# A change to a kernel

A Trainium2 kernel in raw Bass. Each change is traced through the code before it is run; then its result is given, and at the end why.

## The inputs

From the reference program:

~~~python
kernel_name = 'mk_metaformer_d2_conv_nhwc128_02ee6d'
~~~

The reference program's inputs, by name, type and shape:

~~~text
x: float32 [1, 256, 256, 128]
L0_conv_ln_scale: float32 [128]
L0_conv_ln_bias: float32 [128]
L0_conv_Wq: float32 [128, 128]
L0_conv_Wk: float32 [128, 128]
L0_conv_Wv: float32 [128, 128]
L0_conv_Wb: float32 [128, 4]
L0_conv_Wg: float32 [128, 128]
L0_conv_Wo: float32 [128, 128]
L0_ffn_W: float32 [128, 128]
L0_ffn_V: float32 [128, 128]
L0_ffn_gamma: float32 [128]
L0_ffn_beta: float32 [128]
L1_conv_ln_w: float32 [128]
L1_conv_ln_b: float32 [128]
L1_conv_W1: float32 [256, 256]
L1_conv_b1: float32 [256]
L1_conv_W2: float32 [64, 64]
L1_conv_b2: float32 [64]
L1_conv_W3: float32 [4, 4]
L1_conv_b3: float32 [4]
L1_conv_We: float32 [128, 128]
L1_conv_be: float32 [128]
L1_ffn_router_w: float32 [128, 8]
L1_ffn_router_b: float32 [8]
L1_ffn_expert_w: float32 [8, 128, 128]
L1_ffn_expert_b: float32 [8, 128]
~~~

## The kernel

This version passes the check below. Parts that the changes do not touch are left out, as marked.

~~~python
from contextlib import ExitStack
import numpy as np
import concourse.bass as bass
from concourse import mybir
F32 = mybir.dt.float32
F32R = mybir.dt.float32r
I32 = mybir.dt.int32
ACT = mybir.ActivationFunctionType
ALU = mybir.AluOpType
AX = mybir.AxisListType
P = 128
ROWS = 256
COLS = 256
TOK = ROWS * COLS
NT = COLS // P
HEADS, DH = 4, 32
EXPERTS = 8
EPS_LN, EPS_LNC, EPS_BN = 1e-5, 1e-6, 1e-5
TWICE_MUL, TWICE_ADD = 1.0 + EPS_LN, EPS_LN * EPS_LNC
SEG = 64
WARM = 16
LANES = TOK // SEG
G = 2
BATCH = G * P
NB = LANES // BATCH
STEPS = WARM + SEG
BLK = 16
NBLK = SEG // BLK
TOL = 2.0 ** -20
def need(engine, sem, rows, per=1):
    if isinstance(rows, int):
        if rows > 0:
            engine.wait_ge(sem, min(rows, ROWS) * per)
    else:
        engine.wait_ge(sem, rows * per if per > 1 else rows)
def settle(engine, passed):
    engine.sem_inc(passed, 1)
def inside(row, count=ROWS):
    return not isinstance(row, int) or 0 <= row < count
def pipeline(engine, body, first, last, loop_from, loop_to, unroll):
    for k in range(first, loop_from):
        body(k, k % unroll)
    with engine.Fori(0, (loop_to - loop_from) // unroll) as turn:
        for u in range(unroll):
            body(turn * unroll + (loop_from + u), (loop_from + u) % unroll)
    for k in range(loop_to, last):
        body(k, k % unroll)
QR = 4
QT = QR * NT
def norm_pass(nc, io, zt_d, bias_d):
    ctx = ExitStack()
    with ctx:
        def sb(name, shape, dt=F32):
            return ctx.enter_context(nc.sbuf_tensor(name, shape, dt))
        def sem(name):
            return ctx.enter_context(nc.semaphore(name))
        ident = sb("ident0", [P, P])
# ... lines 58 to 68 left out
        psT = [ctx.enter_context(nc.psum_tensor(f"psT0_{i}", [P, 2, 512], F32)) for i in range(2)]
        psB = [ctx.enter_context(nc.psum_tensor(f"psB0_{i}", [P, 512], F32)) for i in range(2)]
        w_in, setup, passed_pool, passed_dve = sem("w_in0"), sem("setup0"), sem("passed_pool0"), sem("passed_dve0")
# ... lines 72 to 81 left out
        def upto(engine, s, n, per=1):
            need(engine, s, min(n, N0) if isinstance(n, int) else n, per)
        block = ctx.enter_context(nc.Block())
        @block.sync
        def _(sp):
            for dst, src in ((ident[:], io["ident"]), (wb[:], io["WbPad"]), (ln_cols[:], io["ln_cols"])):
                sp.dma_start(dst, src).then_inc(w_in, 16)
            def body(m, u):
                if inside(m + 3, N0):
                    upto(sp, xh_s, m)
                    sp.dma_start(x_t[(u + 3) % 4][:], x_v[m + 3]).then_inc(x_in[(u + 3) % 4], 16)
                if inside(m, N0):
                    upto(sp, zt_s, m + 1)
                    sp.dma_start(zt_v[m], zt[u % 2][:]).then_inc(zt_out[u % 2], 16)
                    upto(sp, b_s, m + 1)
                    for r in range(QR):
                        sp.dma_start(b_v[m, r], bias[u % 2][DH * r:DH * r + HEADS, :]).then_inc(b_out[u % 2], 16)
            pipeline(sp, body, FIRST - 1, LAST, LOOP0, LOOP1, U)
            for u in range(2):
                sp.wait_ge(zt_out[u], 16 * N0 // 2)
                sp.wait_ge(b_out[u], 16 * QR * N0 // 2)
        @block.gpsimd
        def _(pool):
            pool.memset(mhalf[:], -0.5).then_inc(setup, 1)
            pool.wait_ge(setup, 1)
            def body(m, u):
                b = u % 2
                if inside(m + 2, N0):
                    upto(pool, mv_s, m + 3)
                    upto(pool, rs_s, m + 2)
                    settle(pool, passed_pool)
                    pool.tensor_scalar(v[:], mv[b][:, :, 1], TWICE_MUL, TWICE_ADD, ALU.mult, ALU.add).then_inc(v_s, 1)
                    upto(pool, v_s, m + 3)
                    upto(pool, xh_s, m + 1)
                    pool.tensor_tensor(rs[b][:], v[:], mhalf[:], ALU.pow).then_inc(rs_s, 1)
            pipeline(pool, body, FIRST, LAST, LOOP0, LOOP1, U)
        @block.vector
        def _(dve):
            def body(m, u):
                b, q = u % 2, (u + 2) % 4
                if inside(m + 2, N0):
                    dve.wait_ge(x_in[q], (m + 2 - q) * 4 + 16)
                    upto(dve, mv_s, m + 2)
                    for t in range(QT):
                        last = dve.bn_stats(stat[:, t, :], x_t[q][:, t, :])
                    last.then_inc(stat_s, 1)
                if inside(m, N0):
                    upto(dve, b_mm, m + 1)
                    upto(dve, b_out[b], m - b, 16 * QR // 2)
                    dve.tensor_scalar(bias[b][:], psB[b][:, 0:COLS], -1.0, None, ALU.mult).then_inc(b_s, 1)
                if inside(m + 2, N0):
                    upto(dve, stat_s, m + 3)
                    upto(dve, v_s, m + 1)
                    upto(dve, xh_s, m + 1)
                    settle(dve, passed_dve)
                    for t in range(QT):
                        last = dve.bn_aggr(mv[b][:, t, :], stat[:, t, :])
                    last.then_inc(mv_s, 1)
                    upto(dve, rs_s, m + 3)
                    upto(dve, mv_s, m + 3)
                    upto(dve, tr_mm, m + 1)
                    for t in range(QT):
                        last = dve.tensor_scalar(xh[b][:, t, :], x_t[q][:, t, :], mv[b][:, t, 0:1], rs[b][:, t:t + 1],
                                                 ALU.subtract, ALU.mult)
                    last.then_inc(xh_s, 1)
            pipeline(dve, body, FIRST, LAST, LOOP0, LOOP1, U)
        @block.scalar
        def _(act):
            act.wait_ge(w_in, 48)
            def body(m, u):
                a = (u + 1) % 2
                if inside(m + 1, N0):
                    upto(act, tr_mm, m + 2)
                    upto(act, zt_out[a], m + 1 - a, 8)
                    upto(act, b_mm, m)
                    for i in range(2):
                        last = act.activation(zt[a][:, i * 512:(i + 1) * 512], psT[a][:, i, :], ACT.Identity,
                                              bias=ln_cols[:, 1:2], scale=ln_cols[:, 0:1])
                    last.then_inc(zt_s, 1)
            pipeline(act, body, FIRST, LAST, LOOP0, LOOP1, U)
        @block.tensor
        def _(pe):
            pe.wait_ge(w_in, 48)
            def body(m, u):
                a = (u + 1) % 2
                if inside(m + 1, N0):
                    upto(pe, xh_s, m + 2)
                    upto(pe, zt_s, m)
                    for t in range(QT):
                        last = pe.transpose(psT[a][:, t // 4, (t % 4) * P:(t % 4 + 1) * P], xh[a][:, t, :], ident[:])
                    last.then_inc(tr_mm, 1)
                if inside(m, N0):
                    upto(pe, zt_s, m + 1)
                    upto(pe, b_s, m - 1)
                    for r in range(QR):
                        last = pe.matmul(psB[u % 2][DH * r:DH * (r + 1), 0:COLS], wb[:],
                                         zt[u % 2][:, r * COLS:(r + 1) * COLS], start=True, stop=True)
                    last.then_inc(b_mm, 1)
            pipeline(pe, body, FIRST, LAST, LOOP0, LOOP1, U)
def attention_pass(nc, io, zt_d, bias_d, t1_d, wx_d, bn_sb):
    ctx = ExitStack()
    with ctx:
        def sb(name, shape, dt=F32):
            return ctx.enter_context(nc.sbuf_tensor(name, shape, dt))
        def ps(name, shape):
            return ctx.enter_context(nc.psum_tensor(name, shape, F32))
        def sem(name):
            return ctx.enter_context(nc.semaphore(name))
        w_s = sb("w_s", [P, 4, P])
        wo_s = sb("wo_s", [P, P])
        wt_s = sb("wt_s", [P, P])
        ident = sb("ident", [P, P])
        half = sb("half", [P, DH])
        mhalf = sb("mhalf", [P, NT])
# ... lines 196 to 222 left out
        psT = [ps(f"psT{i}", [P, 512]) for i in range(2)]
# ... lines 224 to 226 left out
        w_in, setup_d, pad_out, passed_pool, passed_dve = (
            sem(n) for n in ("w_in", "setup_d", "pad_out", "passed_pool", "passed_dve"))
# ... lines 229 to 244 left out
        UNITS = 4
        block = ctx.enter_context(nc.Block())
        @block.sync
        def _(sp):
            loads = [(w_s[:, i, :], io[n]) for i, n in enumerate(("Wq", "Wk", "Wv", "Wg"))]
            loads += [(wo_s[:], io["Wo"]), (wt_s[:], io["WT"]), (ident[:], io["ident"])]
            loads += [(bias[:, t], bias_d[t * P:(t + 1) * P]) for t in range(NT)]
            for dst, src in loads:
                sp.dma_start(dst, src).then_inc(w_in, 16)
            sp.wait_ge(setup_d, 3)
            sp.dma_start(wx_d[:, 0:WARM], pad[:]).then_inc(pad_out, 16)
            def body(k, u):
                if inside(k + 3):
                    need(sp, vg_mm, k)
                    sp.dma_start(zT[(u + 3) % 4][:], z_v[k + 3]).then_inc(z_in[(u + 3) % 4], 16)
                if inside(k + 1):
                    need(sp, t1_s, k - 2)
                    sp.dma_start(x_t[(u + 1) % 4][:], x_v[k + 1]).then_inc(x_in[(u + 1) % 4], 16)
                if inside(k - 3):
                    need(sp, wx_s, k - 2)
                    sp.dma_start(wx_v[k - 3], wx[(u - 3) % 2][:]).then_inc(wx_out[(u - 3) % 2], 16)
                if inside(k - 2):
                    need(sp, t1_s, k - 1)
                    sp.dma_start(t1_v[k - 2], t1[u % 2][:]).then_inc(t1_out[u % 2], 16)
            pipeline(sp, body, FIRST - 2, LAST, LOOP0, LOOP1, U)
            sp.wait_ge(pad_out, 16)
            for u in range(2):
                sp.wait_ge(t1_out[u], 16 * ROWS // 2)
                sp.wait_ge(wx_out[u], 16 * ROWS // 2)
        @block.gpsimd
        def _(pool):
            pool.memset(mhalf[:], -0.5).then_inc(setup_d, 1)
            pool.memset(half[:], 0.5).then_inc(setup_d, 1)
            pool.memset(pad[:], 0.0).then_inc(setup_d, 1)
            pool.wait_ge(setup_d, 3)
            def body(k, u):
                a, b = (u + 1) % 2, u % 2
                if inside(k - 1):
                    need(pool, rtotal_s, k)
                    need(pool, rt_mm, k - 2)
                    pool.tensor_tensor(
                        spread[a][:].rearrange("p t (h d) -> p (t h) d", h=HEADS),
                        rtotal[a][:].unsqueeze(2).to_broadcast([P, NT * HEADS, DH]),
                        half[:].unsqueeze(1).to_broadcast([P, NT * HEADS, DH]), ALU.mult).then_inc(spread_s, 1)
                if inside(k - 2):
                    need(pool, mv2_s, k - 1)
                    need(pool, rs2_s, k - 3)
                    settle(pool, passed_pool)
                    pool.tensor_scalar(v2[b][:], mv2[b][:, :, 1], 1.0, EPS_LN, ALU.mult, ALU.add).then_inc(v2_s, 1)
                    need(pool, v2_s, k - 1)
                    need(pool, yh_s, k - 3)
                    pool.tensor_tensor(rs2[b][:], v2[b][:], mhalf[:], ALU.pow).then_inc(rs2_s, 1)
            pipeline(pool, body, FIRST, LAST, LOOP0, LOOP1, U)
        @block.vector
        def _(dve):
            dve.wait_ge(w_in, 9 * 16)
            def body(k, u):
# ... lines 302 to 354 left out
                if inside(k - 1):
# ... lines 356 to 361 left out
                    need(dve, out_mm, k - 2)
                    dve.tensor_tensor(og[a][:], gated[a][:], psO[:, COLS:2 * COLS], ALU.mult).then_inc(og_s, 1)
            pipeline(dve, body, FIRST, LAST, LOOP0, LOOP1, U)
            dve.wait_ge(wstat_s, ROWS)
            dve.bn_aggr(bn_sb[:, 0:2], wx_stat[:].rearrange("p r s -> p (r s)")).then_inc(wstat_s, 1)
        @block.scalar
        def _(act):
            def body(k, u):
                a, b = (u + 1) % 2, u % 2
                if inside(k):
                    for n in range(UNITS):
                        act.wait_ge(score_s, k * UNITS + n + 1)
                        need(act, tr_mm, k - 1, UNITS)
                        need(act, rtotal_s, k - 1)
                        for t in range(NT):
                            last = act.activation(prob[b][:, t, n, :], score[b][:, t, n, :], ACT.Exp,
                                                  bias=least[b][:, t, n:n + 1], scale=-1.0,
                                                  accum_out=total[b][:, t * HEADS + n:t * HEADS + n + 1])
                        last.then_inc(prob_s, 1)
                if inside(k + 1):
                    need(act, qk_mm, k + 2)
                    need(act, s_mm, k, UNITS)
                    act.activation(qT[a][:], psQK[:, 0:COLS], ACT.Identity, scale=-(DH ** -0.5))
                    act.activation(kT[a][:], psQK[:, COLS:2 * COLS], ACT.Identity).then_inc(qk_s, 1)
                if inside(k):
                    need(act, vg_mm, k + 1)
                    need(act, pv_mm, k - 1)
                    need(act, gated_s, k - 1)
                    act.activation(vv[b][:].rearrange("p t c -> p (t c)"), psVG[:, 0:COLS], ACT.Identity)
                    act.activation(th[b][:], psVG[:, COLS:2 * COLS], ACT.Tanh, scale=0.5).then_inc(vg_s, 1)
                if inside(k - 2):
                    need(act, yT_mm, k - 1)
                    need(act, wx_mm, k - 3)
                    act.activation(yT[b][:], psM[:, 0:COLS], ACT.Identity).then_inc(yT_s, 1)
                    need(act, wx_mm, k - 1)
                    need(act, wstat_s, k - 3)
                    need(act, wx_out[b], k - 2 - b, 8)
                    act.activation(wx[b][:], psM[:, COLS:2 * COLS], ACT.Identity).then_inc(wx_s, 1)
            pipeline(act, body, FIRST, LAST, LOOP0, LOOP1, U)
        @block.tensor
        def _(pe):
            pe.wait_ge(w_in, 9 * 16)
            def body(k, u):
# ... lines 405 to 433 left out
                if inside(k + 1):
# ... lines 435 to 437 left out
                    pe.matmul(psQK[:, 0:COLS], w_s[:, 0, :], zT[q][:], start=True, stop=True)
                    pe.matmul(psQK[:, COLS:2 * COLS], w_s[:, 1, :], zT[q][:], start=True, stop=True).then_inc(qk_mm, 1)
                if inside(k):
                    need(pe, vg_s, k)
                    for j in range(NT):
                        pe.matmul(psVG[:, j * P:(j + 1) * P], zT[u % 4][:, j * P:(j + 1) * P], w_s[:, 2, :],
                                  start=True, stop=True)
                    pe.matmul(psVG[:, COLS:2 * COLS], w_s[:, 3, :], zT[u % 4][:], start=True, stop=True).then_inc(vg_mm, 1)
                if inside(k - 1):
                    need(pe, probT_s, k, UNITS)
# ... lines 448 to 462 left out
                        last = pe.transpose(psO[:, COLS + t * P:COLS + (t + 1) * P], spread[a][:, t, :], ident[:])
                    last.then_inc(rt_mm, 1)
                if inside(k - 2):
                    need(pe, yT_s, k - 1)
                    pe.matmul(psM[:, COLS:2 * COLS], wt_s[:], yT[b][:], start=True, stop=True).then_inc(wx_mm, 1)
            pipeline(pe, body, FIRST, LAST, LOOP0, LOOP1, U)
def recurrence_pass(nc, io, t1_d, wx_d, t2_d, bn_sb):
    ctx = ExitStack()
    with ctx:
        def sb(name, shape, dt=F32):
            return ctx.enter_context(nc.sbuf_tensor(name, shape, dt))
        def ps(name, shape):
            return ctx.enter_context(nc.psum_tensor(name, shape, F32))
        def sem(name):
            return ctx.enter_context(nc.semaphore(name))
        vt_s = sb("vt_s", [P, P])
        ident = sb("ident_r", [P, P])
# ... lines 480 to 486 left out
        wxb = [sb(f"wxb{i}", [P, WARM + BATCH * SEG]) for i in range(2)]
        y = [sb(f"y{g}", [P, BLK, P]) for g in range(G)]
        pre = [sb(f"pre{g}", [P, 2, P]) for g in range(G)]
        t1b = [[sb(f"t1b{g}{i}", [P, BLK, P]) for i in range(2)] for g in range(G)]
        warm_mask = sb("warm_mask", [P, LANES])
        end_mask = sb("end_mask", [P, 1])
        starts = sb("starts", [P, LANES])
        ends = sb("ends", [P, 1 + LANES])
        guess = [sb(f"guess{g}", [P, P]) for g in range(G)]
        off = sb("off", [P, LANES])
        off2 = sb("off2", [P, LANES])
        off_max = sb("off_max", [P, 1])
        off_bad = sb("off_bad", [P, 1])
        ones = sb("ones_r", [P, 1])
        again = sb("again", [1, 1], I32)
        psY = [ps(f"psY{g}", [P, 512]) for g in range(G)]
        psT = [[ps(f"psT{g}{i}", [P, 4, P]) for i in range(2)] for g in range(G)]
        psF = ps("psF", [P, 512])
        c_in, c_ready, bn_c, bn_p = sem("c_in"), sem("c_ready"), sem("bn_c"), sem("bn_p")
        wx_in = [sem(f"wx_in{i}") for i in range(2)]
        wx_free = sem("wx_free")
        mm = [sem(f"mm{g}") for g in range(G)]
        pre_s = [sem(f"pre_s{g}") for g in range(G)]
        y_s = [sem(f"y_s{g}") for g in range(G)]
        guess_s = [sem(f"guess_s{g}") for g in range(G)]
        start_s = [sem(f"start_s{g}") for g in range(G)]
        begin_s = [sem(f"begin_s{g}") for g in range(G)]
        end_s = sem("end_s")
        tr = [sem(f"tr{g}") for g in range(G)]
        t2_s = [sem(f"t2_s{g}") for g in range(G)]
        t1_in = [[sem(f"t1_in{g}{i}") for i in range(2)] for g in range(G)]
        t2_out = [[sem(f"t2_out{g}{i}") for i in range(2)] for g in range(G)]
        off_s, bad_s, sum_mm, again_s, seen = sem("off_s"), sem("bad_s"), sem("sum_mm"), sem("again_s"), sem("seen")
        passed_r = {e: sem("passed_" + e + "2") for e in ("sp", "act", "pe", "dve")}
        CREDIT_OUT, CREDIT_T2 = 16, 2
        t1_v = t1_d.rearrange("(b g p k s) c -> b g k p s c", g=G, p=P, k=NBLK, s=BLK)
        t2_v = t2_d.rearrange("(b g p k s) c -> b g k p s c", g=G, p=P, k=NBLK, s=BLK)
        block = ctx.enter_context(nc.Block())
        def passes(engine, one_pass, passed):
            with engine.register("n_pass") as n_pass, engine.register("go_on") as go_on:
                engine.reg_mov(n_pass, 0)
                engine.reg_mov(go_on, 1)
                with engine.While(lambda: go_on):
                    n = engine.snap(n_pass)
                    one_pass(n)
                    engine.wait_ge(again_s, n + 1)
                    settle(engine, passed)
                    engine.reg_load(go_on, again[0:1, 0:1])
                    engine.drain().then_inc(seen, 1)
                    engine.reg_add(n_pass, n_pass, 1)
        @block.sync
        def _(sp):
            for dst, src in ((vt_s[:], io["VT"]), (ident[:], io["ident"]), (gb[:], io["bn_cols"])):
                sp.dma_start(dst, src).then_inc(c_in, 16)
            for g in range(G):
                for i in range(2):
                    sp.nop().then_inc(t2_out[g][i], CREDIT_OUT)
            def one_pass(n):
                def load_t1(b, k, g):
                    sp.wait_ge(t2_out[g][k % 2], (n * NB + b) * (8 * NBLK) + (k // 2) * 16 + CREDIT_OUT)
                    sp.dma_start(t1b[g][k % 2][:], t1_v[b, g, k]).then_inc(t1_in[g][k % 2], 16)
                with sp.Fori(0, NB // 2) as pair:
                    for i in range(2):
                        b = pair * 2 + i
                        sp.wait_ge(wx_free, n * NB + b + 1)
                        sp.dma_start(wxb[i][:], wx_d[:, bass.ds(b * (BATCH * SEG), WARM + BATCH * SEG)]
                                     ).then_inc(wx_in[i], 16)
                        for k in range(2):
                            for g in range(G):
                                load_t1(b, k, g)
                        for k in range(NBLK):
                            for g in range(G):
                                sp.wait_ge(t2_s[g], ((n * NB + b) * NBLK + (k + 1)) * 4 + CREDIT_T2)
                                sp.dma_start(t2_v[b, g, k], t1b[g][k % 2][:]).then_inc(t2_out[g][k % 2], 16)
                            if k + 2 < NBLK:
                                for g in range(G):
                                    load_t1(b, k + 2, g)
                for g in range(G):
                    for i in range(2):
                        sp.wait_ge(t2_out[g][i], (n + 1) * (NB * NBLK * 8) + CREDIT_OUT)
            passes(sp, one_pass, passed_r["sp"])
        @block.gpsimd
        def _(pool):
            pool.memset(mhalf[:], -0.5).then_inc(bn_p, 1)
            pool.tensor_scalar(var_e[:], bn_sb[:, 1:2], 1.0, EPS_BN, ALU.mult, ALU.add).then_inc(bn_p, 1)
            pool.wait_ge(bn_p, 2)
            pool.tensor_tensor(rstd[:], var_e[:], mhalf[:], ALU.pow).then_inc(bn_p, 1)
        @block.vector
        def _(dve):
            dve.nop().then_inc(wx_free, 2)
            for g in range(G):
                dve.nop().then_inc(t2_s[g], CREDIT_T2)
            dve.memset(ones[:], 1.0)
            dve.memset(warm_mask[:], 1.0).then_inc(bn_c, 1)
            dve.memset(end_mask[:], 0.0)
            dve.memset(ends[:], 0.0).then_inc(bn_c, 1)
# ... lines 583 to 588 left out
            dve.wait_ge(bn_p, 3)
            dve.tensor_tensor(bn_a[:], gb[:, 0:1], rstd[:], ALU.mult).then_inc(bn_c, 1)
            dve.wait_ge(bn_c, 4)
            dve.tensor_tensor(am[:], bn_a[:], bn_sb[:, 0:1], ALU.mult).then_inc(bn_c, 1)
            dve.wait_ge(bn_c, 5)
            dve.tensor_tensor(bn_b[:], gb[:, 1:2], am[:], ALU.subtract).then_inc(c_ready, 1)
            dve.wait_ge(c_ready, 1)
            def one_pass(n):
                with dve.Fori(0, NB // 2) as pair:
                    for i in range(2):
# ... lines 599 to 601 left out
                        wv = wxb[i][:]
                        dve.wait_ge(wx_in[i], n * (NB // 2 * 16) + pair * 16 + 16)
                        def step(s, j, g, now):
                            dve.wait_ge(mm[g], base + now + 1)
                            dve.scalar_tensor_tensor(
                                pre[g][:, j % 2, :],
                                wv[:, bass.ds(s + g * P * SEG, P, SEG)] if not isinstance(s, int)
                                else wv[:, s + g * P * SEG:s + g * P * SEG + (P - 1) * SEG + 1:SEG],
                                bn_a[:, 0:1], psY[g][:, 0:P], ALU.mult, ALU.add).then_inc(pre_s[g], 1)
                        for j in range(WARM):
                            for g in range(G):
                                step(j, j, g, j)
                        for g in range(G):
                            lanes = bass.ds(b * BATCH + g * P, P)
                            dve.wait_ge(y_s[g], base + WARM)
                            dve.tensor_tensor(guess[g][:], y[g][:, BLK - 1, :], warm_mask[:, lanes],
                                              ALU.mult).then_inc(guess_s[g], 1)
                        for g in range(G):
                            lanes = bass.ds(b * BATCH + g * P, P)
                            dve.wait_ge(guess_s[g], nb + 1)
                            dve.scalar_tensor_tensor(starts[:, lanes], ends[:, lanes], end_mask[:, 0:1], guess[g][:],
                                                     ALU.mult, ALU.add).then_inc(start_s[g], 1)
                        for g in range(G):
                            lanes = bass.ds(b * BATCH + g * P, P)
                            dve.wait_ge(start_s[g], nb + 1)
                            dve.tensor_scalar(y[g][:, BLK - 1, :], starts[:, lanes], 1.0, None,
                                              ALU.mult).then_inc(begin_s[g], 1)
                        with dve.Fori(0, NBLK // 2) as k2:
                            for ki in range(2):
                                k = k2 * 2 + ki
                                for g in range(G):
                                    dve.wait_ge(t1_in[g][ki], nb * (8 * NBLK) + k2 * 16 + 16)
                                for j in range(BLK):
                                    for g in range(G):
                                        step(k * BLK + (WARM + j), j, g, k * BLK + (WARM + j))
                                    if j % 4 == 1 and j > 4:
                                        add_states(nb, k, ki, (j - 5) // 4)
                                add_states(nb, k, ki, 3)
                        for g in range(G):
                            dve.wait_ge(y_s[g], base + STEPS)
                            last = dve.tensor_scalar(ends[:, bass.ds(b * BATCH + g * P + 1, P)], y[g][:, BLK - 1, :], 1.0,
                                                     None, ALU.mult)
                        last.then_inc(wx_free, 1)
                dve.wait_ge(wx_free, (n + 1) * NB + 2)
                dve.tensor_tensor(off[:], starts[:], ends[:, 0:LANES], ALU.subtract).then_inc(off_s, 1)
                dve.wait_ge(off_s, n * 3 + 1)
                dve.tensor_tensor(off2[:], off[:], off[:], ALU.mult).then_inc(off_s, 1)
                dve.wait_ge(off_s, n * 3 + 2)
                dve.tensor_reduce(off_max[:], off2[:], AX.X, ALU.max).then_inc(off_s, 1)
                dve.wait_ge(off_s, n * 3 + 3)
                dve.tensor_scalar(off_bad[:], off_max[:], TOL * TOL, None, ALU.is_gt).then_inc(bad_s, 1)
                dve.memset(warm_mask[:], 0.0)
                dve.memset(end_mask[:], 1.0)
                dve.wait_ge(sum_mm, n + 1)
                dve.tensor_copy(again[0:1, 0:1], psF[0:1, 0:1]).then_inc(again_s, 1)
                dve.wait_ge(seen, n * 4 + 3)
            def add_states(nb, k, ki, quad):
                for g in range(G):
                    dve.wait_ge(tr[g], (nb * NBLK + k) * 4 + quad + 1)
                    part = t1b[g][ki][:, 4 * quad:4 * quad + 4, :]
                    dve.tensor_tensor(part, psT[g][quad % 2][:], part, ALU.add).then_inc(t2_s[g], 1)
            passes(dve, one_pass, passed_r["dve"])
        @block.scalar
        def _(act):
            act.wait_ge(c_ready, 1)
            def one_pass(n):
                with act.Fori(0, NB) as b:
                    base = (n * NB + b) * STEPS
                    with act.Fori(0, STEPS, BLK) as s0:
                        for j in range(BLK):
                            for g in range(G):
                                act.wait_ge(pre_s[g], base + s0 + (j + 1))
                                act.activation(y[g][:, j, :], pre[g][:, j % 2, :], ACT.Sigmoid,
                                               bias=bn_b[:, 0:1]).then_inc(y_s[g], 1)
            passes(act, one_pass, passed_r["act"])
        @block.tensor
        def _(pe):
            pe.wait_ge(c_in, 48)
            pe.wait_ge(bn_c, 3)
            def one_pass(n):
                with pe.Fori(0, NB) as b:
                    nb = n * NB + b
                    base = nb * STEPS
                    def step(j, g):
                        pe.matmul(psY[g][:, 0:P], vt_s[:], y[g][:, (j - 1) % BLK, :], start=True,
                                  stop=True).then_inc(mm[g], 1)
                    def transposes(k, quad):
                        for g in range(G):
                            pe.wait_ge(t2_s[g], (nb * NBLK + k) * 4 + quad + 1)
                            for q in range(4):
                                last = pe.transpose(psT[g][quad % 2][:, q, :], y[g][:, 4 * quad + q, :], ident[:])
                            last.then_inc(tr[g], 1)
                    pe.wait_ge(wx_free, nb + 2)
                    for j in range(WARM):
                        for g in range(G):
                            if j:
                                pe.wait_ge(y_s[g], base + j)
                            step(j, g)
                    with pe.Fori(0, NBLK) as k:
                        for j in range(BLK):
                            for g in range(G):
                                if j == 0:
                                    pe.wait_ge(begin_s[g], nb + 1)
                                pe.wait_ge(y_s[g], base + k * BLK + (WARM + j))
                                step(j, g)
                            if j % 4 == 0 and j:
                                transposes(k, j // 4 - 1)
                        for g in range(G):
                            pe.wait_ge(y_s[g], base + k * BLK + (WARM + BLK))
                        transposes(k, 3)
                pe.wait_ge(bad_s, n + 1)
                pe.matmul(psF[0:1, 0:1], off_bad[:], ones[:], start=True, stop=True).then_inc(sum_mm, 1)
            passes(pe, one_pass, passed_r["pe"])
HALVES = 2
WID = 4
TILES = HALVES * WID
NM = ROWS // WID
FOLDED = 4
ROUTE, GAP = 15, 8
SUMS = 3
FX = 16
def mixer_pass(nc, io, t2_d, out_d):
    ctx = ExitStack()
    with ctx:
        def sb(name, shape, dt=F32):
            return ctx.enter_context(nc.sbuf_tensor(name, shape, dt))
        def ps(name, shape):
            return ctx.enter_context(nc.psum_tensor(name, shape, F32))
        def sem(name):
            return ctx.enter_context(nc.semaphore(name))
        ident = sb("ident_m", [P, P])
        ln_w, ln_b, be = sb("ln_w", [P, P]), sb("ln_b", [P, P]), sb("be", [P, P])
# ... lines 734 to 786 left out
        gateTl = [sb(f"gateTl{u}", [TILES * EXPERTS, P], F32R) for u in range(2)]
        acc = [sb(f"acc{u}", [P, TILES, P]) for u in range(2)]
        scaled = [sb(f"scaled{h}", [P, TILES // 2, EXPERTS // 2, P]) for h in range(HALVES)]
        psC = ps("psC", [P, 2, 512])
        psD = ps("psD", [P, 2, 512])
        psE = [ps(f"psE{i}", [P, 2, 512]) for i in range(2)]
        w_in, fold, fold_v = sem("w_in3"), sem("fold3"), sem("fold_v3")
        t2_in = [sem(f"t2_in{u}") for u in range(4)]
        statc_s, mvc_s, nmc_s, vc_s, rsc_s, bsc_s, t2e_s, xc_s, xw_s, xb_s, ug_s = (
            sem(n) for n in ("statc_s", "mvc_s", "nmc_s", "vc_s", "rsc_s", "bsc_s", "t2e_s", "xc_s", "xw_s", "xb_s",
                             "ug_s"))
        mix_mm, mT_s, we_mm, t3_s = sem("mix_mm"), sem("mT_s"), sem("we_mm"), sem("t3_s")
        state_s, mve_s, nme_s, ve_s, rse_s, bse_s, xe_s, xeT_mm, xh_s, xl_s = (
            sem(n) for n in ("state_s", "mve_s", "nme_s", "ve_s", "rse_s", "bse_s", "xe_s", "xeT_mm", "xh_sm", "xl_s"))
        route_mm, logit_s, route_s, th_s, gateT_mm, gateTh_s, eb_mm, acc_s = (
            sem(n) for n in ("route_mm", "logit_s", "route_s", "th_s", "gateT_mm", "gateTh_s", "eb_mm", "acc_s"))
        gateTl_s = sem("gateTl_s")
        ex_mm, ex_s, scaled_s, sum_s = sem("ex_mm"), sem("ex_s"), sem("scaled_s"), sem("sum_s")
        out_s = [sem(f"out_s{u}") for u in range(2)]
        passed_pool, passed_dve, passed_pe = sem("passed_pool3"), sem("passed_dve3"), sem("passed_pe3")
        def view(d):
            return d.rearrange("(h g n v) c -> h g n v c", h=HALVES, g=8, v=FX)
        t2_v, out_v = view(t2_d), view(out_d)
        FIRST, LAST, LOOP0, LOOP1, U = -3, NM, 4, 60, 4
        PAIRS = TILES // 2
        flat = "p t c -> p (t c)"
        def place(v, m, q, h):
            n = m * 4 - q * 4
            s = slice(n, n + FX) if isinstance(n, int) else bass.ds(n, FX)
            return v[h, :, s, q * WID:(q + 1) * WID, :]
        def upto(engine, s, n, per=1):
            need(engine, s, min(n, NM) if isinstance(n, int) else n, per)
        block = ctx.enter_context(nc.Block())
        @block.sync
        def _(sp):
            loads = [(ident[:], io["ident"]), (ln_w[:], io["ln_w"]), (ln_b[:], io["ln_b"]), (be[:], io["be"]),
                     (w1[:], io["W1"].rearrange("(t p) g -> p t g", t=2)),
                     (w2[:], io["W2e"].rearrange("(t p) g -> p t g", t=2)),
                     (w3t[:], io["W3eT"].rearrange("(t p) g -> p t g", t=2)),
                     (b12[:], io["b12"]), (b3[:], io["b3"]), (wet[:], io["WeT"]), (rw[:], io["rw"]),
                     (rb[:], io["rb"]), (dec[:], io["dec"]), (ew[:], io["ew"]), (eb[:], io["eb"])]
            for dst, src in loads:
                sp.dma_start(dst, src).then_inc(w_in, 16)
            def body(m, u):
                if inside(m + 4, NM):
                    upto(sp, xc_s, m + 1)
                    upto(sp, t2e_s, m + 1)
                    for h in range(HALVES):
                        sp.dma_start(t2[u][:, h * WID:(h + 1) * WID, :], place(t2_v, m + 4, u, h)
                                     ).then_inc(t2_in[u], 16)
                if inside(m - 1, NM):
                    q = (u - 1) % 4
                    for h in range(HALVES):
                        sp.wait_ge(sum_s, (m - 1) * 2 * SUMS + (h + 1) * SUMS)
                        sp.dma_start(place(out_v, m - 1, q, h), acc[q % 2][:, h * WID:(h + 1) * WID, :]
                                     ).then_inc(out_s[q % 2], 16)
            pipeline(sp, body, FIRST - 1, LAST + 1, LOOP0, LOOP1, U)
            for u in range(2):
                sp.wait_ge(out_s[u], 32 * NM // 2)
        @block.gpsimd
        def _(pool):
            pool.wait_ge(fold_v, FOLDED)
            def factors(n, mv, mv_s, mul, add, nm, nm_s, v, v_s, rs, rs_s, bs, bs_s, used_s):
                upto(pool, mv_s, n + 1)
                upto(pool, bs_s, n)
                pool.tensor_tensor(nm[:], mv[:, :, 0], minus[:], ALU.mult).then_inc(nm_s, 1)
                upto(pool, rs_s, n)
                settle(pool, passed_pool)
                pool.tensor_scalar(v[:], mv[:, :, 1], mul, add, ALU.mult, ALU.add).then_inc(v_s, 1)
                upto(pool, v_s, n + 1)
                upto(pool, used_s, n - 1)
                pool.tensor_tensor(rs[:], v[:], mhalf[:], ALU.pow).then_inc(rs_s, 1)
                upto(pool, rs_s, n + 1)
                upto(pool, nm_s, n + 1)
                pool.tensor_tensor(bs[:], nm[:], rs[:], ALU.mult).then_inc(bs_s, 1)
            def sum_half(n, v, h):
                x, hs, before = scaled[h], slice(h * WID, (h + 1) * WID), n * 2 * SUMS + h * SUMS
                pool.wait_ge(scaled_s, n * TILES + (h + 1) * TILES // 2)
                pool.tensor_tensor(x[:, :, 0:2, :], x[:, :, 0:2, :], x[:, :, 2:4, :], ALU.add).then_inc(sum_s, 1)
                pool.wait_ge(sum_s, before + 1)
                pool.tensor_tensor(x[:, :, 0, :], x[:, :, 0, :], x[:, :, 1, :], ALU.add).then_inc(sum_s, 1)
                pool.wait_ge(sum_s, before + 2)
                pool.wait_ge(ex_s, n * 4 * TILES + (h + 1) * 2 * TILES)
                pool.tensor_tensor(acc[v][:, hs, :], acc[v][:, hs, :], x[:, :, 0, :], ALU.add).then_inc(sum_s, 1)
            def body(m, u):
                a, b = (u + 1) % 2, u % 2
                if inside(m + 2, NM):
                    upto(pool, xw_s, m + 3)
                    upto(pool, ug_s, m + 2)
                    pool.tensor_tensor(xb[:], xw[:], ln_b[:].unsqueeze(1).to_broadcast([P, TILES, P]),
                                       ALU.add).then_inc(xb_s, 1)
                if inside(m - 1, NM):
                    sum_half(m - 1, a, 1)
                if inside(m + 3, NM):
                    q = (u + 3) % 4
                    pool.wait_ge(t2_in[q], (m + 3 - q) * 8 + 32)
                    upto(pool, t3_s, m + 2)
                    for h in range(HALVES):
                        hs = slice(h * WID, (h + 1) * WID)
                        last = pool.tensor_tensor(t2e[a][:, hs, :], t2[q][:, hs, :],
                                                  out_b[:, h, :].unsqueeze(1).to_broadcast([P, WID, P]), ALU.add)
                    last.then_inc(t2e_s, 1)
                if inside(m + 3, NM):
                    factors(m + 3, mvc, mvc_s, TWICE_MUL, TWICE_ADD, nmc, nmc_s, vc, vc_s, rsc[a], rsc_s, bsc[a],
                            bsc_s, xc_s)
                if inside(m, NM):
                    sum_half(m, b, 0)
                if inside(m + 2, NM):
                    factors(m + 2, mve, mve_s, 1.0, EPS_LN, nme, nme_s, ve, ve_s, rse[b], rse_s, bse[b], bse_s, xe_s)
            pipeline(pool, body, FIRST, LAST + 1, LOOP0, LOOP1, U)
# ... lines 897 to 958 left out
                def route_next():
                    for n in steps:
                        route(m + 1, a, n)
                        break
# ... lines 963 to 1045 left out
            def scale_pair(m, b, p):
                for i in range(2):
                    t = 2 * p + i
                    act.wait_ge(ex_mm, (m * PAIRS + p) * 4 + 2 + i + 1)
                    if t == 0:
                        upto(act, route_s, m + 1, ROUTE)
                    if t % WID == 0 and not (isinstance(m, int) and m == 0):
                        act.wait_ge(sum_s, (m - 1) * 2 * SUMS + (t // WID + 1) * SUMS)
                    for e in range(4):
                        last = act.activation(scaled[t // WID][:, t % WID, e, :], psE[i][:, 1, e * P:(e + 1) * P],
                                              ACT.Identity, scale=gate[b][:, t, 4 + e:5 + e])
                    last.then_inc(scaled_s, 1)
# ... lines 1058 to 1131 left out
            def split3(out, x_h, x_l, w_h, w_l):
                pe.matmul(out, x_h, w_h, start=True, stop=False)
                pe.matmul(out, x_h, w_l, start=False, stop=False)
                return pe.matmul(out, x_l, w_h, start=False, stop=True)
            def transpose_gates(m, a):
                upto(pe, route_s, m + 2, ROUTE)
                upto(pe, t3_s, m + 3)
                settle(pe, passed_pe)
                pe.transpose(psD[0:TILES * EXPERTS, 0, 0:P], gate[a][:].rearrange("p t e -> p (t e)"),
                             ident[:]).then_inc(gateT_mm, 1)
# ... lines 1142 to 1196 left out
def metaformer(nc, io, out_d):
    zt_d = nc.dram_tensor("zt_scratch", [P, TOK], F32, kind="Internal").ap()
    bias_d = nc.dram_tensor("bias_scratch", [ROWS, HEADS, COLS], F32, kind="Internal").ap()
    t1_d = nc.dram_tensor("t1_scratch", [TOK, P], F32, kind="Internal").ap()
    t2_d = nc.dram_tensor("t2_scratch", [TOK, P], F32, kind="Internal").ap()
    wx_d = nc.dram_tensor("wx_scratch", [P, WARM + TOK], F32, kind="Internal").ap()
    with nc.sbuf_tensor("bn_sb", [P, 2], F32) as bn_sb:
        norm_pass(nc, io, zt_d, bias_d)
        attention_pass(nc, io, zt_d, bias_d, t1_d, wx_d, bn_sb)
        recurrence_pass(nc, io, t1_d, wx_d, t2_d, bn_sb)
        mixer_pass(nc, io, t2_d, out_d)
# ... lines 1208 to 1243 left out
def kernel(**inputs):
    import concourse.bacc as bacc
    from concourse.bass_utils import run_bass_kernel_spmd
    arrays = layouts({n: np.asarray(v) for n, v in inputs.items()})
    nc = bacc.Bacc("TRN2", target_bir_lowering=False, num_devices=1)
    io = {n: nc.dram_tensor("in_" + n, v.shape, F32, kind="ExternalInput").ap() for n, v in arrays.items()}
    out = nc.dram_tensor("out", (TOK, P), F32, kind="ExternalOutput").ap()
    metaformer(nc, io, out)
    r = run_bass_kernel_spmd(nc, [{"in_" + n: v for n, v in arrays.items()}], core_ids=[0])
    return r.results[0]["out"].reshape(1, ROWS, COLS, P)
~~~

## The check

Each version is built for the chip and then run in the instruction-level simulator with its race detector on. The run must end, and the outputs must be finite and agree with the reference within bounds. A version can fail by a data race, a semaphore race, a deadlock, NaN or inf, wrong values, a read of memory that it has not written, or a refusal by the build. The simulator fills memory that was never written with NaN and refuses most reads of bytes that still belong to an earlier tile.

## Change 1, to the kernel above

~~~diff
--- before.py
+++ after.py
@@ -17,15 +17,16 @@
 EXPERTS = 8
 EPS_LN, EPS_LNC, EPS_BN = 1e-5, 1e-6, 1e-5
 TWICE_MUL, TWICE_ADD = 1.0 + EPS_LN, EPS_LN * EPS_LNC
-SEG = 64
+SEG = 32
 WARM = 16
 LANES = TOK // SEG
-G = 2
+G = 4
 BATCH = G * P
 NB = LANES // BATCH
 STEPS = WARM + SEG
-BLK = 16
+BLK = 8
 NBLK = SEG // BLK
+QUADS = BLK // 4
 TOL = 2.0 ** -20
 def need(engine, sem, rows, per=1):
     if isinstance(rows, int):
@@ -185,8 +186,10 @@
             return ctx.enter_context(nc.sbuf_tensor(name, shape, dt))
         def ps(name, shape):
             return ctx.enter_context(nc.psum_tensor(name, shape, F32))
+        sems = []
         def sem(name):
-            return ctx.enter_context(nc.semaphore(name))
+            sems.append(nc.alloc_semaphore(name))
+            return sems[-1]
         w_s = sb("w_s", [P, 4, P])
         wo_s = sb("wo_s", [P, P])
         wt_s = sb("wt_s", [P, P])
@@ -466,6 +469,8 @@
                     need(pe, yT_s, k - 1)
                     pe.matmul(psM[:, COLS:2 * COLS], wt_s[:], yT[b][:], start=True, stop=True).then_inc(wx_mm, 1)
             pipeline(pe, body, FIRST, LAST, LOOP0, LOOP1, U)
+    nc.all_engine_barrier()
+    nc.clear_and_free_semaphores(sems)
 def recurrence_pass(nc, io, t1_d, wx_d, t2_d, bn_sb):
     ctx = ExitStack()
     with ctx:
@@ -493,15 +498,13 @@
         starts = sb("starts", [P, LANES])
         ends = sb("ends", [P, 1 + LANES])
         guess = [sb(f"guess{g}", [P, P]) for g in range(G)]
-        off = sb("off", [P, LANES])
-        off2 = sb("off2", [P, LANES])
+        off = warm_mask
         off_max = sb("off_max", [P, 1])
         off_bad = sb("off_bad", [P, 1])
         ones = sb("ones_r", [P, 1])
         again = sb("again", [1, 1], I32)
         psY = [ps(f"psY{g}", [P, 512]) for g in range(G)]
-        psT = [[ps(f"psT{g}{i}", [P, 4, P]) for i in range(2)] for g in range(G)]
-        psF = ps("psF", [P, 512])
+        psT = [ps(f"psTr{g}", [P, 4, P]) for g in range(G)]
         c_in, c_ready, bn_c, bn_p = sem("c_in"), sem("c_ready"), sem("bn_c"), sem("bn_p")
         wx_in = [sem(f"wx_in{i}") for i in range(2)]
         wx_free = sem("wx_free")
@@ -511,14 +514,13 @@
         guess_s = [sem(f"guess_s{g}") for g in range(G)]
         start_s = [sem(f"start_s{g}") for g in range(G)]
         begin_s = [sem(f"begin_s{g}") for g in range(G)]
-        end_s = sem("end_s")
         tr = [sem(f"tr{g}") for g in range(G)]
         t2_s = [sem(f"t2_s{g}") for g in range(G)]
         t1_in = [[sem(f"t1_in{g}{i}") for i in range(2)] for g in range(G)]
         t2_out = [[sem(f"t2_out{g}{i}") for i in range(2)] for g in range(G)]
         off_s, bad_s, sum_mm, again_s, seen = sem("off_s"), sem("bad_s"), sem("sum_mm"), sem("again_s"), sem("seen")
         passed_r = {e: sem("passed_" + e + "2") for e in ("sp", "act", "pe", "dve")}
-        CREDIT_OUT, CREDIT_T2 = 16, 2
+        CREDIT_OUT, CREDIT_T2 = 16, 1
         t1_v = t1_d.rearrange("(b g p k s) c -> b g k p s c", g=G, p=P, k=NBLK, s=BLK)
         t2_v = t2_d.rearrange("(b g p k s) c -> b g k p s c", g=G, p=P, k=NBLK, s=BLK)
         block = ctx.enter_context(nc.Block())
@@ -545,22 +547,24 @@
                 def load_t1(b, k, g):
                     sp.wait_ge(t2_out[g][k % 2], (n * NB + b) * (8 * NBLK) + (k // 2) * 16 + CREDIT_OUT)
                     sp.dma_start(t1b[g][k % 2][:], t1_v[b, g, k]).then_inc(t1_in[g][k % 2], 16)
-                with sp.Fori(0, NB // 2) as pair:
-                    for i in range(2):
-                        b = pair * 2 + i
-                        sp.wait_ge(wx_free, n * NB + b + 1)
-                        sp.dma_start(wxb[i][:], wx_d[:, bass.ds(b * (BATCH * SEG), WARM + BATCH * SEG)]
-                                     ).then_inc(wx_in[i], 16)
-                        for k in range(2):
+                def load_wx(b):
+                    sp.wait_ge(wx_free, n * NB + b + 1)
+                    sp.dma_start(wxb[b % 2][:], wx_d[:, b * (BATCH * SEG):(b + 1) * (BATCH * SEG) + WARM]
+                                 ).then_inc(wx_in[b % 2], 16)
+                load_wx(0)
+                for b in range(NB):
+                    for k in range(2):
+                        for g in range(G):
+                            load_t1(b, k, g)
+                    if b + 1 < NB:
+                        load_wx(b + 1)
+                    for k in range(NBLK):
+                        for g in range(G):
+                            sp.wait_ge(t2_s[g], ((n * NB + b) * NBLK + (k + 1)) * QUADS + CREDIT_T2)
+                            sp.dma_start(t2_v[b, g, k], t1b[g][k % 2][:]).then_inc(t2_out[g][k % 2], 16)
+                        if k + 2 < NBLK:
                             for g in range(G):
-                                load_t1(b, k, g)
-                        for k in range(NBLK):
-                            for g in range(G):
-                                sp.wait_ge(t2_s[g], ((n * NB + b) * NBLK + (k + 1)) * 4 + CREDIT_T2)
-                                sp.dma_start(t2_v[b, g, k], t1b[g][k % 2][:]).then_inc(t2_out[g][k % 2], 16)
-                            if k + 2 < NBLK:
-                                for g in range(G):
-                                    load_t1(b, k + 2, g)
+                                load_t1(b, k + 2, g)
                 for g in range(G):
                     for i in range(2):
                         sp.wait_ge(t2_out[g][i], (n + 1) * (NB * NBLK * 8) + CREDIT_OUT)
@@ -626,17 +630,16 @@
                             dve.wait_ge(start_s[g], nb + 1)
                             dve.tensor_scalar(y[g][:, BLK - 1, :], starts[:, lanes], 1.0, None,
                                               ALU.mult).then_inc(begin_s[g], 1)
-                        with dve.Fori(0, NBLK // 2) as k2:
-                            for ki in range(2):
-                                k = k2 * 2 + ki
+                        for j in range(SEG):
+                            if j % BLK == 0:
                                 for g in range(G):
-                                    dve.wait_ge(t1_in[g][ki], nb * (8 * NBLK) + k2 * 16 + 16)
-                                for j in range(BLK):
-                                    for g in range(G):
-                                        step(k * BLK + (WARM + j), j, g, k * BLK + (WARM + j))
-                                    if j % 4 == 1 and j > 4:
-                                        add_states(nb, k, ki, (j - 5) // 4)
-                                add_states(nb, k, ki, 3)
+                                    dve.wait_ge(t1_in[g][j // BLK % 2], nb * (8 * NBLK) + (j // BLK // 2 * 16 + 16))
+                            for g in range(G):
+                                step(WARM + j, j, g, WARM + j)
+                                if j % 4 == 1 and j > 4:
+                                    add_states(nb, j // 4 - 1, g)
+                        for g in range(G):
+                            add_states(nb, SEG // 4 - 1, g)
                         for g in range(G):
                             dve.wait_ge(y_s[g], base + STEPS)
                             last = dve.tensor_scalar(ends[:, bass.ds(b * BATCH + g * P + 1, P)], y[g][:, BLK - 1, :], 1.0,
@@ -645,21 +648,20 @@
                 dve.wait_ge(wx_free, (n + 1) * NB + 2)
                 dve.tensor_tensor(off[:], starts[:], ends[:, 0:LANES], ALU.subtract).then_inc(off_s, 1)
                 dve.wait_ge(off_s, n * 3 + 1)
-                dve.tensor_tensor(off2[:], off[:], off[:], ALU.mult).then_inc(off_s, 1)
+                dve.tensor_tensor(off[:], off[:], off[:], ALU.mult).then_inc(off_s, 1)
                 dve.wait_ge(off_s, n * 3 + 2)
-                dve.tensor_reduce(off_max[:], off2[:], AX.X, ALU.max).then_inc(off_s, 1)
+                dve.tensor_reduce(off_max[:], off[:], AX.X, ALU.max).then_inc(off_s, 1)
                 dve.wait_ge(off_s, n * 3 + 3)
                 dve.tensor_scalar(off_bad[:], off_max[:], TOL * TOL, None, ALU.is_gt).then_inc(bad_s, 1)
                 dve.memset(warm_mask[:], 0.0)
                 dve.memset(end_mask[:], 1.0)
                 dve.wait_ge(sum_mm, n + 1)
-                dve.tensor_copy(again[0:1, 0:1], psF[0:1, 0:1]).then_inc(again_s, 1)
+                dve.tensor_copy(again[0:1, 0:1], psY[0][0:1, 0:1]).then_inc(again_s, 1)
                 dve.wait_ge(seen, n * 4 + 3)
-            def add_states(nb, k, ki, quad):
-                for g in range(G):
-                    dve.wait_ge(tr[g], (nb * NBLK + k) * 4 + quad + 1)
-                    part = t1b[g][ki][:, 4 * quad:4 * quad + 4, :]
-                    dve.tensor_tensor(part, psT[g][quad % 2][:], part, ALU.add).then_inc(t2_s[g], 1)
+            def add_states(nb, quad, g):
+                dve.wait_ge(tr[g], nb * (SEG // 4) + (quad + 1))
+                part = t1b[g][quad // QUADS % 2][:, 4 * (quad % QUADS):4 * (quad % QUADS) + 4, :]
+                dve.tensor_tensor(part, psT[g][:], part, ALU.add).then_inc(t2_s[g], 1)
             passes(dve, one_pass, passed_r["dve"])
         @block.scalar
         def _(act):
@@ -685,32 +687,30 @@
                     def step(j, g):
                         pe.matmul(psY[g][:, 0:P], vt_s[:], y[g][:, (j - 1) % BLK, :], start=True,
                                   stop=True).then_inc(mm[g], 1)
-                    def transposes(k, quad):
-                        for g in range(G):
-                            pe.wait_ge(t2_s[g], (nb * NBLK + k) * 4 + quad + 1)
-                            for q in range(4):
-                                last = pe.transpose(psT[g][quad % 2][:, q, :], y[g][:, 4 * quad + q, :], ident[:])
-                            last.then_inc(tr[g], 1)
+                    def transposes(quad, g):
+                        pe.wait_ge(t2_s[g], nb * (SEG // 4) + (quad + CREDIT_T2))
+                        for q in range(4):
+                            last = pe.transpose(psT[g][:, q, :], y[g][:, 4 * (quad % QUADS) + q, :], ident[:])
+                        last.then_inc(tr[g], 1)
                     pe.wait_ge(wx_free, nb + 2)
                     for j in range(WARM):
                         for g in range(G):
                             if j:
                                 pe.wait_ge(y_s[g], base + j)
                             step(j, g)
-                    with pe.Fori(0, NBLK) as k:
-                        for j in range(BLK):
-                            for g in range(G):
-                                if j == 0:
-                                    pe.wait_ge(begin_s[g], nb + 1)
-                                pe.wait_ge(y_s[g], base + k * BLK + (WARM + j))
-                                step(j, g)
+                    for j in range(SEG):
+                        for g in range(G):
+                            if j == 0:
+                                pe.wait_ge(begin_s[g], nb + 1)
+                            pe.wait_ge(y_s[g], base + (WARM + j))
+                            step(j, g)
                             if j % 4 == 0 and j:
-                                transposes(k, j // 4 - 1)
-                        for g in range(G):
-                            pe.wait_ge(y_s[g], base + k * BLK + (WARM + BLK))
-                        transposes(k, 3)
+                                transposes(j // 4 - 1, g)
+                    for g in range(G):
+                        pe.wait_ge(y_s[g], base + STEPS)
+                        transposes(SEG // 4 - 1, g)
                 pe.wait_ge(bad_s, n + 1)
-                pe.matmul(psF[0:1, 0:1], off_bad[:], ones[:], start=True, stop=True).then_inc(sum_mm, 1)
+                pe.matmul(psY[0][0:1, 0:1], off_bad[:], ones[:], start=True, stop=True).then_inc(sum_mm, 1)
             passes(pe, one_pass, passed_r["pe"])
 HALVES = 2
 WID = 4
@@ -790,6 +790,7 @@
         psC = ps("psC", [P, 2, 512])
         psD = ps("psD", [P, 2, 512])
         psE = [ps(f"psE{i}", [P, 2, 512]) for i in range(2)]
+        passed_pool, passed_dve, passed_pe = sem("passed_pool3"), sem("passed_dve3"), sem("passed_pe3")
         w_in, fold, fold_v = sem("w_in3"), sem("fold3"), sem("fold_v3")
         t2_in = [sem(f"t2_in{u}") for u in range(4)]
         statc_s, mvc_s, nmc_s, vc_s, rsc_s, bsc_s, t2e_s, xc_s, xw_s, xb_s, ug_s = (
@@ -803,7 +804,6 @@
         gateTl_s = sem("gateTl_s")
         ex_mm, ex_s, scaled_s, sum_s = sem("ex_mm"), sem("ex_s"), sem("scaled_s"), sem("sum_s")
         out_s = [sem(f"out_s{u}") for u in range(2)]
-        passed_pool, passed_dve, passed_pe = sem("passed_pool3"), sem("passed_dve3"), sem("passed_pe3")
         def view(d):
             return d.rearrange("(h g n v) c -> h g n v c", h=HALVES, g=8, v=FX)
         t2_v, out_v = view(t2_d), view(out_d)
~~~

### Trace

1. The hunks, in order.
 - Constants: SEG 64→32, G 2→4, BLK 16→8, new QUADS = 2. LANES = 65536/32 = 2048, BATCH = 512, NB = 4, STEPS = 48, NBLK = 4.
 - attention_pass: semaphores come from `nc.alloc_semaphore`, kept in `sems`. After the `with`, `nc.all_engine_barrier()` and `nc.clear_and_free_semaphores(sems)` follow.
 - recurrence SBUF and PSUM: `off = warm_mask`, `off2` gone, `psT` one bank per g, `psF` gone, `end_s` gone, CREDIT_T2 = 1.
 - sp: `load_wx` is prefetched one batch ahead and the b loop is unrolled.
 - dve: the segment loop is unrolled and `add_states(nb, quad, g)` works per g. `off` is squared in place, and `again` is read from psY[0].
 - pe: `transposes(quad, g)` works per g, and the final sum goes to psY[0].
 - mixer: the passed_* semaphores are allocated earlier.

2. PSUM space. psY is 4 tensors of [P,512] F32, 2 KiB each, so 4 banks. psT is 4 tensors of [P,4,128] F32, 2 KiB each, so 4 banks. The total is 8 banks of 8, which fits.

3. SBUF space, per partition. wxb was 2×(16+256·64)·4 = 131,200 B and is now 2×(16+512·32)·4 = 131,200 B.
 - y: before 2·16·128·4 = 16,384; now 4·8·512 = 16,384.
 - pre: 2·1024 = 2,048 → 4·1024 = 4,096.
 - t1b: 4·8,192 = 32,768 → 8·4,096 = 32,768.
 - warm_mask, starts, ends: 3·4,096+4 → 3·8,192+4 = 24,580.
 - guess: 1,024 → 2,048.
 - off, off2: 8,192 → 0.
 - The printed buffers now sum to 131,200+16,384+4,096+32,768+24,580+2,048 = 211,076, plus vt_s and ident 1,024 = 212,100 B. Small ones (end_mask, off_max, off_bad, ones, again, bn columns, bn_sb) come to tens of bytes, perhaps 300 with padding.
 - The SBUF page of the Trainium skill gives about 208 KiB usable = 212,992 B. That leaves less than 900 B. The omitted lines 480 to 486 hold seven lines: gb, mhalf, var_e, rstd, bn_a, am, bn_b, which the uses show as one- or two-column tensors. gb is 8 B and the other six 4 B each: 32 B. Even at 32 B per tensor the thirteen small tensors take 416 B, so the total is about 212,516 B. The deletion of off2 and the alias of off look fitted to this. It closes with a few hundred bytes to spare.

4. Semaphores. Recurrence per g has mm, pre_s, y_s, guess_s, start_s, begin_s, tr, t2_s = 8, plus t1_in 2 and t2_out 2: 12·4 = 48. The others are 4+2+1+5+4 = 16, so 64 in all, well below 256. The attention semaphores are cleared after a barrier that follows Block exit. Does any attention increment arrive after the clear? sp ends with waits on pad_out, t1_out and wx_out. The input DMAs were consumed by waits. The last dve increment `wstat_s` on bn_aggr and the last pool increment `rs2_s` are compute increments; Block exit and the barrier stand after them. Whether the builder's barrier drains engines is not printed. A freed id is reused from zero only after the clear, and the clear is placed after the barrier.

5. Reuse of freed ids by the later passes: recurrence takes its semaphores from the pool through `nc.semaphore`. Those passes end by scope exit. mixer moves `passed_pool` and others to the front of its allocation. This changes only which ids they get; names and uses are unchanged. `settle` increments them and no printed line waits on them. Could a nonzero id reach a wait? Whether recurrence semaphores left nonzero can be reused in mixer is a matter for the scope release of `nc.semaphore`, whose body is not printed. The attention ids are cleared explicitly.

6. Credits. dve posts t2_s[g] += 1. pe for quad 0, nb 0 waits `nb*8 + (0 + 1)` = 1, met by the credit. For quad 1 it waits 2, met after add_states quad 0 (1+1). That add is the read of psT[g] from the previous quad, so the single bank is free. sp waits `(nb*4 + k+1)*2 + 1`: for k=0, 3 = credit plus 2 adds, right. SEG//4 = 8 = NBLK·QUADS, so the bases agree; for nb=1, quad 0 waits 9 = 1+8.

7. pe order and deadlock, per g. pe at j=4 waits y_s ≥ base+20, steps, then transposes(0,g). dve at j=5 does step(WARM+5), then add_states(nb, 0, g), which waits tr ≥ 1. pe posts mm for j=5 after all transposes at j=4, so tr arrives before. At j=8 pe does transposes(1,g), waiting t2_s ≥ 2. dve's add of quad 0 at j=5 g precedes it. dve's guard is `j % 4 == 1 and j > 4`: j = 5, 9, 13, ..., 29 give quad j//4−1 = 0..6, and the tail gives 7. pe: j = 4,...,28 give 0..6, and the tail gives 7. Equal. In the tail pe needs t2_s ≥ nb·8+8, that is 7 adds, done at j=29. No cycle.

8. The y ring, BLK = 8. act writes y[g][:, j] for j = 0..7 with s0 in steps of 8 over STEPS = 48, an exact 6 trips. State s of the segment sits in slot s % 8, since WARM = 16 is a multiple of 8. transposes(quad) reads slots 4(quad%2)..+3. Quad 0 (states 0..3, slots 0..3) is transposed by pe at j=4 and overwritten by state 8 in slot 0. act needs pre_s for step 24, which needs mm of j=8, which pe issues after transposes(0) at j=4. What of quad 1 (states 4..7)? pe transposes it at j=8 after step(8); slot 4 is overwritten by state 12, needing mm of j=12. Safe. State 7 must be complete: at j=8 the wait y_s ≥ base+24 covers it. At the tail, y_s ≥ base+48.
 The matmul of the next batch, j=0 warm, reads slot (−1)%8 = 7. dve's `ends` read of slot 7 precedes wx_free, and pe waits wx_free ≥ nb+2. For nb=0 it is met by the credit 2; for nb=1 it needs 3, one batch finished. Good. Does the first matmul see initialised y slot 7? Lines 583 to 588 are left out; the changed code uses the same `y[g][:, BLK-1, :]` name as BLK−1, and they cannot be judged if they name something else. In the warm phase act overwrites slot 0 at s0=8: its pre depends on mm of step 8, which follows the matmul that read slot 0 (step 1). Fine.
 begin_s: dve writes slot 7 with starts after y_s ≥ base+16, and pe reads it after begin_s. pe's step 16 has not yet been issued, so only act's slot 7 write precedes it. pe step 8, which also reads slot 7, is over.

9. pre and psY. pre has 2 slots by j%2. dve step j writes pre[j%2], which act read at step j−2; dve waits mm of step j, whose matmul waited y_s of j−1. Covers it. psY[g] is rewritten by the step j+1 matmul after y_s of j, which followed pre_s of j. At j=0 of the segment y_s base+16 covers it. For warm j=0 of the next batch wx_free covers it.
 Bank collisions: each psY and psT is its own bank, so psY[0] and psT[0] never share one.

10. The final sum in psY[0]. pe waits `bad_s ≥ n+1`, posted by dve after all steps, so dve's psY[0] reads are over and the write is ordered. dve copies psY[0][0,0] after sum_mm. The next pass's first matmul writes psY[0]: pe passes `again_s ≥ n+1` first, posted by that copy. Ordered. The matmul has start=True, so stale bits do not matter.

11. warm_mask as off. In pass n the mask is read in `guess`, all waited through guess_s. off is then written after wx_free. Is the mask right for pass 1? `dve.memset(warm_mask[:], 0.0)` follows the `off_s ≥ n*3+3` wait, so the reduce is finished. In pass 0 warm_mask is 1.0 from the memset, perhaps edited in the omitted lines. The next pass reads the memset's value after the intervening waits (`sum_mm`, `seen`). The memset itself carries no semaphore: is the later `guess` read of it by dve ordered? It was so before as well: tensor_copy's again_s and the drain in `passes` (`engine.drain().then_inc(seen, 1)`) stand between, and the drain waits for idle. The squaring in place is elementwise on the same address, two-source, after the off_s wait. The off_bad memset-neighbour hazard: `off_max` is separate from the mask. Closed by the drain.
 Any write-after-write between `off` in place (inc off_s) and memset is covered by off_s 3, whose reduce waited for off_s 2.

12. DMA side: load_wx(b+1) waits wx_free ≥ n·4+b+2. For b=0: 2, met by credit, buffer 1 free at once. For b=1: load_wx(2) waits n·4+3, one batch finished, and it reuses buffer 0. Does sp block before batch 1's stores? It has issued load_t1(1, 0..1), and batch 0's stores were all issued. Batch 0 finishing needs only batch 0's own loads, all issued by then. Good. At n=1, load_wx(0) waits 5: credit 2 + 3 batches, already 6. dve waits wx_in[i] ≥ n·32 + pair·16+16: NB//2·16 = 32, right. Two loads to one buffer never overlap.
 t1: load_t1 waits t2_out ≥ (nbatch)·32 + (k//2)·16+16; each t2_out gets 2 stores per batch = 32. Right. dve waits t1_in ≥ nb·32 + (j//8//2)·16+16; j=16 gives 32. Right. But dve's wait at j=8 is for buffer 1, while add of quad 1 (buffer 0) happens at j=9; at j=16 the wait is for block 2 in buffer 0. Is buffer 0's block 0 already stored? Quads 0 and 1 were added at j=5 and 9, so sp can store and reload. At j=24: block 3 in buffer 1 needs quads 2 and 3, added at j=13 and 17. Good. No cycle.
 `ends` slice max is 3·512+3·128+1+128 = 2049 = 1+LANES. wx slice end is 4·16384+16 = WARM+TOK.

13. The wv access: s + g·4096 + 127·32 + 1; s is at most 47, giving 47+12288+4064 = 16399 < 16400. For g: `step(WARM + j, j, g, WARM + j)` has integer s, so the `WARM` slice with step SEG is used. `(P-1)*SEG+1` yields 128 elements. Batch order t1_v "(b g p k s)" is 4·4·128·4·8 = 65536. Good.

14. Numerics: WARM is 16 still, and shorter segments double the boundaries. The check loop compares starts with ends and repeats until it agrees, so correctness holds. In repeated passes t1b is reread from t1_d, which is not overwritten. `seen` waits n·4+3 are unchanged. `off_s` increments three per pass still.

15. Race on the semaphores: t2_s[g] credit nop and adds come from dve alone. wx_free comes from dve alone. In `ends`, only the last of four tensor_scalars increments wx_free, and act's next write of y slot 7 is 8 steps later. pe's matmul of the next batch reads y, and dve's ends are only read on dve: `starts` in the next batch reads ends after y_s waits and others. The final off reads after wx_free. The g<3 writes precede the last one on the in-order queue.

16. Weighing. No count disagrees. What remains is the tight SBUF total (a few hundred bytes spare) and the unseen barrier and clear semantics. The riskiest new access is pe's transpose into the single psT[g] while dve adds from it, closed by `pe.wait_ge(t2_s[g], nb * (SEG // 4) + (quad + CREDIT_T2))`. The forecast is a pass.

Verdict before the run: it passes the check (chance of passing: 77 in 100).

### Result

The version failed with a semaphore race.

~~~text
SemaphoreRace: SP (I-4428) increments semaphore 121:c_in from 0 to 16 but is not ordered after Pool (I-4424), which cleared it: on hardware the increment may land before that and be discarded.
~~~

## Trying a fix

The message says that SP's instruction I-4428 raises semaphore 121, now `c_in`, from 0 to 16 with no order after Pool's I-4424, which cleared it. The change added `nc.all_engine_barrier()` and then `nc.clear_and_free_semaphores(sems)` at the end of `attention_pass`. The barrier orders the earlier uses before the clear. Nothing printed orders the other engines after it. `recurrence_pass` takes the freed number for `c_in`, and SP's constant loads there start with `.then_inc(c_in, 16)` and no wait on Pool, so the increment may land first and be wiped. Step 4 checked only the side before the clear. A repair must hold every engine until Pool has cleared. One barrier directly after the clear serves all reused numbers; a wait before `c_in` alone would leave `bn_c`, `t2_out` and the others open.

~~~diff
--- before.py
+++ after.py
@@ -472,4 +472,5 @@
     nc.all_engine_barrier()
     nc.clear_and_free_semaphores(sems)
+    nc.all_engine_barrier()
 def recurrence_pass(nc, io, t1_d, wx_d, t2_d, bn_sb):
     ctx = ExitStack()
~~~

With a barrier on each side, Pool clears after all old uses and every engine starts `recurrence_pass` after the clear, so the increment of `c_in` and those of the other reused numbers are ordered. The patch adds no buffer and no named semaphore. The risks are a fault in the new recurrence schedule that this early stop hid, and the mixer's reuse of numbers. The trace's counts for `t2_s`, `tr` and the y ring agree, so a pass is likelier. Chance of passing: 82 in 100.

The patched version passed the check.

The pass confirms that the missing order lay after the clear; the patched version was not run on a chip. The second barrier cures the fault and keeps all of change 1, giving up any overlap of recurrence setup with Pool's clear. No other clear is printed. The cause's "would leave `bn_c`, `t2_out` and the others open" is wrong for `t2_out`: SP's credit `nop` follows its `c_in` loads in program order.

## Why change 1 failed

The deciding rule comes from the message: the first increment on a reused semaphore must be ordered after its clear. In the kernel before change 1, attention used `nc.semaphore(name)` and had no such explicit clear.

A chip could be harmed too: the overview page of the Trainium skill says engines run in parallel and synchronize only through semaphores. With an increment lost, `pe.wait_ge(c_in, 48)` would never be met and the kernel would hang (not run).

The trace in hindsight. Step 4 went wrong. It closed with "A freed id is reused from zero only after the clear, and the clear is placed after the barrier." Text order was taken for execution order across engines, and the first increment of the next pass was never tested. DVE's credit `nop` increments on `wx_free` and `t2_s` open their block with no wait either. Step 5 repeated the gap with "The attention ids are cleared explicitly", and step 16 set the matter aside as "unseen barrier and clear semantics", although the missing second ordering was visible in the printed code.

Step 15 set out to look for semaphore races but asked only which engine increments `t2_s` and `wx_free`, not whether those increments come after the clear. Its account of `ends` holds. Only the last of the four `ends` writes increments `wx_free`, but the Vector engine page of the Trainium skill warns of a same-engine read-after-write with no semaphore between two consecutive operations. Here the final read follows `dve.wait_ge(wx_free, (n + 1) * NB + 2)`, and in the next batch DVE's waits on `mm[g]` and `y_s[g]` stand between. The patched version keeps those lines and the check accepted them.

To carry over. When a change clears and frees semaphores between phases, check both sides of the clear: old uses must be ordered before it, and every engine's first increment on a reused id must be ordered after it, for instance by a barrier following the clear.
